# A change to a kernel

A Trainium2 kernel in raw Bass. Each change is traced through the code before it is run; then its result is given, and at the end why.

## The inputs

From the reference program:

~~~python
kernel_name = 'mk_xattn_seq_d1_seqx_r2_5494d4'
~~~

The reference program's inputs, by name, type and shape:

~~~text
x: float32 [8, 512, 512]
ctx_1024: float32 [8, 120, 512]
L0_xattn_Wq: float32 [512, 512]
L0_xattn_Wkv: float32 [1024, 512]
L0_xattn_Wo: float32 [512, 512]
L0_xattn_bo: float32 [512]
L0_xattn_ln_q_g: float32 [512]
L0_xattn_ln_q_b: float32 [512]
L0_xattn_ln_kv_g: float32 [512]
L0_xattn_ln_kv_b: float32 [512]
L0_xattn_W1: float32 [2048, 512]
L0_xattn_b1: float32 [2048]
L0_xattn_W2: float32 [512, 2048]
L0_xattn_b2: float32 [512]
~~~

## The kernel

This version passes the check below. Parts that the changes do not touch are left out, as marked.

~~~python
from contextlib import ExitStack
import concourse.bass as bass
from concourse import mybir
F32 = mybir.dt.float32
F32R = mybir.dt.float32r
ALU = mybir.AluOpType
ACT = mybir.ActivationFunctionType
AX = mybir.AxisListType
P = 128
B, NQ, D = 8, 512, 512
NK = 120
H, HD = 16, 32
DFF = 4 * D
KT = D // P
GH = P // HD
NG = H // GH
QT = NQ // P
FT = DFF // P
CB = 4
CHUNKS = B // CB
CTOK = CB * NK
SCALE = float(HD) ** -0.5
EPS = 1e-5
V_GQ, V_BQ, V_GK, V_BK, V_BO, V_B2, V_B1 = 0, KT, 2 * KT, 3 * KT, 4 * KT, 5 * KT, 6 * KT
NV = 6 * KT + FT
SLOTS = NG * QT
T_LAG = 5
PV_STEP = {9: 0, 14: 1, 1: 2, 5: 3}
OUT_STEP = {13: 0, 15: 1, 2: 2, 6: 3}
LN_SLOT = 0
LN_APPLY = 6
LNT_SLOT = 7
Q_NEXT = {13: 2, 14: 2, 15: 2}
Q_NOW = {0: 2, 1: 2, 2: 2, 3: 2, 4: 2}
WO_BEFORE = {5: 2, 6: 1, 7: 2, 8: 2, 9: 2, 10: 2, 11: 2, 12: 3}
Q_EVAC = {1: 1, 3: 2, 5: 3, 15: 0}
X2_EVAC = {8: 0, 10: 1, 12: 2, 13: 3}
X2_SPLIT = {8: 0, 9: 1, 10: 2, 11: 3}
LAST_W_HI, LAST_W_LO = {8: 0, 10: 1}, {12: 0, 14: 1}
TAIL_HIDDEN = {1: 0, 3: 1}
TAIL_SILU = {4: 0, 6: 1}
TAIL_H = {5: 0, 7: 1}
TAIL_W_HI, TAIL_W_LO = {5: 2, 8: 3}, {6: 2, 8: 3}
def units(table, step, skip=0):
    done = skip + sum(n for s, n in table.items() if s < step)
    return [divmod(done + j, KT) for j in range(table.get(step, 0))]
def cross_attention_block(nc, x, xT, ctx_in, wqT, wkT, wvT, woT, w1c, w2c, vecs, yT):
    k_scr = nc.dram_tensor("k_scratch", [B, P, NG, 2, NK], F32).ap()
    v_scr = nc.dram_tensor("v_scratch", [B, P, D], F32).ap()
    x2_scr = nc.dram_tensor("x2_scratch", [B, KT, P, NQ], F32).ap()
    with ExitStack() as outer:
        def sem(name):
            return outer.enter_context(nc.semaphore(name))
        vec = outer.enter_context(nc.sbuf_tensor("vec", [P, NV], F32))
        bank = [outer.enter_context(nc.psum_tensor(f"bank{i}", [P, 512], F32)) for i in range(8)]
        def placed(place, name, shape, dt=F32):
            return place.enter_context(nc.sbuf_tensor(name, shape, dt))
        def weights(m, place):
            return [placed(place, f"{n}_{m}", [P, 512], F32R) for n in ("w1_hi", "w1_lo", "w2_hi", "w2_lo")]
        ffn_w = [weights(0, outer)]
        early = ExitStack()
        def sb(name, shape, dt=F32):
            return early.enter_context(nc.sbuf_tensor(name, shape, dt))
        wk_hi, wk_lo = sb("wk_hi", [P, KT, D], F32R), sb("wk_lo", [P, KT, D], F32R)
        wv_hi, wv_lo = sb("wv_hi", [P, KT, D], F32R), sb("wv_lo", [P, KT, D], F32R)
        wq_hi, wq_lo = sb("wq_hi", [P, KT, D], F32R), sb("wq_lo", [P, KT, D], F32R)
        x_tok = sb("x_tok", [P, QT, D])
        xn_hi, xn_lo = sb("xn_hi", [P, KT, NQ], F32R), sb("xn_lo", [P, KT, NQ], F32R)
        q_hi, q_lo = sb("q_hi", [P, KT, NQ], F32R), sb("q_lo", [P, KT, NQ], F32R)
        k_diag = sb("k_diag", [P, NG, 2, GH * NK], F32R)
        wo_hi, wo_lo = sb("wo_hi", [P, KT, D], F32R), sb("wo_lo", [P, KT, D], F32R)
# ... lines 72 to 74 left out
        eps, var_eps, minus_half, rstd = (sb(n, [P, QT]) for n in ("eps", "var_eps", "minus_half", "rstd"))
        x_f = sb("x_f", [P, 2, NQ])
        o_hi, o_lo = sb("o_hi", [P, KT, NQ], F32R), sb("o_lo", [P, KT, NQ], F32R)
        k_out_hi, k_out_lo = sb("k_out_hi", [P, 2, CTOK], F32R), sb("k_out_lo", [P, 2, CTOK], F32R)
        v_now = sb("v_now", [P, D])
        probs = sb("probs", [P, 2, QT, GH * NK])
        probs_t = sb("probs_t", [P, 2 * GH, NQ])
# ... lines 82 to 89 left out
        def sl(name, shape, dt=F32):
            return late.enter_context(nc.sbuf_tensor(name, shape, dt))
        w_raw = sl("w_raw", [P, 2, 2, 512])
        x2_in = sl("x2_in", [P, KT, NQ])
        x2_hi, x2_lo = sl("x2_hi", [P, KT, NQ], F32R), sl("x2_lo", [P, KT, NQ], F32R)
        ffn_w += [weights(m, late) for m in range(1, 4)]
        h_f = sl("h_f", [P, 2, NQ])
        h_hi, h_lo = sl("h_hi", [P, 2, NQ], F32R), sl("h_lo", [P, 2, NQ], F32R)
        y_out = sl("y_out", [P, 2, NQ])
        Q_OVER = 7
        ffn_w += [weights(m, late) for m in range(4, Q_OVER)]
        x2_res = sl("x2_res", [P, KT, NQ])
        ffn_w += [weights(m, late) for m in range(Q_OVER, FT)]
        raw_a = xT_now
        raw_b = probs[:, :, :, :].rearrange("p a t n -> p (a t n)")[:, 0:KT * D].rearrange("p (k n) -> p k n", k=KT)
        ctx_tok = [probs_t[0:NK, c * CB:(c + 1) * CB, :] for c in range(CHUNKS)]
        cn = [(o_hi, o_lo), (q_hi, q_lo)]
        v_out = x2_out
        ln_bank, proj, s_bank, t_bank, o_bank = bank[0], bank[1:3], bank[3:5], bank[5:7], bank[7]
        acc2 = [bank[0], bank[7], bank[1], bank[2]]
        acc1 = bank[3:7]
        vec_loaded, ident_zero, ident_ready, consts_ready, k_zero = sem("vec_loaded"), sem("ident_zero"), sem("ident_ready"), sem("consts_ready"), sem("k_zero")
        ctx_loaded = [sem(f"ctx_loaded{c}") for c in range(CHUNKS)]
        x_loaded, xT_loaded, v_loaded = sem("x_loaded"), sem("xT_loaded"), sem("v_loaded")
        k_loaded = [sem("k01_loaded"), sem("k23_loaded")]
        w_loaded = {n: sem(f"w{n}_loaded") for n in "kvqo"}
        w_hi_done = {n: sem(f"w{n}_hi_done") for n in "kvqo"}
        w_lo_done = {n: sem(f"w{n}_lo_done") for n in "kvqo"}
        k_stored = [sem("k_stored0"), sem("k_stored1")]
        stored = [sem("stored0"), sem("stored1")]
        V_STORES = 16 * B // 2
        X2_STORES = V_STORES + 16 * B * KT // 2
        Y_STORES = X2_STORES + 16 * B * KT // 2
        stats_step, aggregated, var_done, rstd_done, ln_done = sem("stats_step"), sem("aggregated"), sem("var_done"), sem("rstd_done"), sem("ln_done")
        lnt_ready, xf_done, xhi_done, xn_ready = sem("lnt_ready"), sem("xf_done"), sem("xhi_done"), sem("xn_ready")
        k_mm, v_mm, q_mm, wo_mm = sem("k_mm"), sem("v_mm"), sem("q_mm"), sem("wo_mm")
        khi_done, k_evac, v_evac = sem("khi_done"), sem("k_evac"), sem("v_evac")
        qhi_done, q_ready, x2_evac = sem("qhi_done"), sem("q_ready"), sem("x2_evac")
# ... lines 128 to 133 left out
        FIRST, LAST, TAIL = 0, B - 1, B
        def is_at(i, n):
            return isinstance(i, int) and i == n
        def each_batch(eng, step):
            step(FIRST)
            with eng.Fori(1, LAST) as i:
                step(i)
            step(LAST)
            step(TAIL)
        block = outer.enter_context(nc.Block())
        @block.sync
        def _(sp):
            sp.dma_start(ctx_tok[0], ctx_in[0:CTOK, :].rearrange("(t p) d -> p t d", p=NK)).then_inc(ctx_loaded[0], 16)
            sp.dma_start(raw_a[:, :, :], wkT.rearrange("(k p) n -> p k n", p=P)).then_inc(w_loaded["k"], 16)
            sp.dma_start(vec[:, :], vecs).then_inc(vec_loaded, 16)
            sp.dma_start(ctx_tok[1], ctx_in[CTOK:2 * CTOK, :].rearrange("(t p) d -> p t d", p=NK)).then_inc(ctx_loaded[1], 16)
            sp.dma_start(raw_b, wvT.rearrange("(k p) n -> p k n", p=P)).then_inc(w_loaded["v"], 16)
            sp.dma_start(x_tok[:, :, :], x[0].rearrange("(t p) d -> p t d", p=P)).then_inc(x_loaded, 16)
            sp.wait_ge(w_lo_done["k"], 1)
            sp.dma_start(raw_a[:, :, :], wqT.rearrange("(k p) n -> p k n", p=P)).then_inc(w_loaded["q"], 16)
            sp.wait_ge(w_lo_done["v"], 1)
            sp.dma_start(raw_b, woT.rearrange("(k p) n -> p k n", p=P)).then_inc(w_loaded["o"], 16)
            for c in range(CHUNKS):
                for g in range(NG):
                    sp.wait_ge(k_evac, c * NG + g + 1)
                    for part, src in enumerate((k_out_hi, k_out_lo)):
                        sp.dma_start(k_scr[c * CB:(c + 1) * CB, :, g, part, :].rearrange("b p n -> p b n"),
                                     src[:, g % 2, :].bitcast(F32).rearrange("p (b n) -> p b n", b=CB)).then_inc(k_stored[g % 2], 16)
                for b in range(CB):
                    sp.wait_ge(v_evac, c * CB + b + 1)
                    sp.dma_start(v_scr[c * CB + b, 0:NK], v_out[0:NK, b % 2, :]).then_inc(stored[b % 2], 16)
            def load_k(b, half):
                groups = slice(2 * half, 2 * half + 2)
                for j in range(GH):
                    rows = slice(HD * j, HD * (j + 1))
                    sp.dma_start(k_diag[rows, groups, :, j * NK:(j + 1) * NK].bitcast(F32),
                                 k_scr[b, rows, groups, :, :]).then_inc(k_loaded[half], 16)
            for s in range(2):
                sp.wait_ge(k_stored[s], 16 * 2 * NG // 2 * CHUNKS)
                sp.wait_ge(stored[s], V_STORES)
            sp.wait_ge(k_zero, 1)
            load_k(0, 0)
            load_k(0, 1)
            def load_weights(m):
                if m >= 2:
                    sp.wait_ge(wlo2_done, m - 1)
                sp.dma_start(w_raw[:, m % 2, 0, :], w1c[m]).then_inc(wraw_loaded[m % 2], 16)
                sp.dma_start(w_raw[:, m % 2, 1, :], w2c[m]).then_inc(wraw_loaded[m % 2], 16)
            def batch(i):
                first, tail = is_at(i, FIRST), is_at(i, TAIL)
                if is_at(i, LAST):
                    for s in range(2):
                        sp.wait_ge(stored[s], V_STORES + 16 * KT // 2)
                    sp.dma_start(x2_in[:, :, :], x2_scr[0].rearrange("k p n -> p k n")).then_inc(x2_loaded, 16)
                    load_weights(0)
                    load_weights(1)
                if not tail and not is_at(i, LAST):
                    sp.wait_ge(lnt_ready, (i + CHUNKS + 1) * KT)
                    sp.dma_start(x_tok[:, :, :], x[i + 1].rearrange("(t p) d -> p t d", p=P)).then_inc(x_loaded, 16)
                if not first:
                    if not tail:
                        sp.wait_ge(s_ready, i * SLOTS)
                        load_k(i, 1)
                    sp.wait_ge(stored[1], V_STORES + 16 * KT // 2 * (i - 1))
                    sp.dma_start(xT_now[:, :, :], xT[i - 1]).then_inc(xT_loaded, 16)
                if not tail:
                    if not first:
                        sp.wait_ge(o_mm, i * NG)
                    sp.dma_start(v_now[0:NK, :], v_scr[i, 0:NK]).then_inc(v_loaded, 16)
                if not tail and not is_at(i, LAST):
                    sp.wait_ge(s_ready, i * SLOTS + 2 * QT)
                    load_k(i + 1, 0)
                if tail:
                    for m in range(2, 4):
                        load_weights(m)
                if not first:
                    for m in range(KT):
                        sp.wait_ge(x2_evac, (i - 1) * KT + m + 1)
                        sp.dma_start(x2_scr[i - 1, m], x2_out[:, m % 2, :]).then_inc(stored[m % 2], 16)
            sp.wait_ge(w_lo_done["q"], 1)
            each_batch(sp, batch)
            for m in range(4, FT):
                load_weights(m)
            for s in range(2):
                sp.wait_ge(stored[s], X2_STORES)
            sp.wait_ge(attn_done, 4)
            def keep_residual(b):
                sp.wait_ge(x2_split, (b + 1) * KT)
                sp.dma_start(x2_res[:, :, :], x2_in[:, :, :]).then_inc(res_ready, 16)
            def store_y(b):
                for m in range(KT):
                    sp.wait_ge(y_done, b * KT + m + 1)
                    sp.dma_start(yT[b, m], y_out[:, m % 2, :]).then_inc(stored[m % 2], 16)
            keep_residual(0)
            with sp.Fori(1, B) as b:
                sp.wait_ge(res_ready, 16 * b)
# ... lines 230 to 233 left out
            for s in range(2):
                sp.wait_ge(stored[s], Y_STORES)
        @block.gpsimd
        def _(pool):
            pool.memset(ident[:, :], 0.0).then_inc(ident_zero, 1)
            pool.wait_ge(ident_zero, 1)
            pool.affine_select(out=ident[:, :], in_=ident[:, :], compare_op=ALU.not_equal, fill=1.0, base=0,
                               pattern=[[-1, P]], channel_multiplier=1).then_inc(ident_ready, 1)
            pool.memset(k_diag[:, :, :, :].bitcast(F32), 0.0).then_inc(k_zero, 1)
            def inverse_deviation(rows, unit):
                pool.wait_ge(aggregated, unit + 1)
                pool.tensor_tensor(var_eps[0:rows, :], mean_var[0:rows, :, 1], eps[0:rows, :], ALU.add).then_inc(var_done, 1)
                pool.wait_ge(var_done, unit + 1)
                pool.tensor_tensor(rstd[0:rows, :], var_eps[0:rows, :], minus_half[0:rows, :], ALU.pow).then_inc(rstd_done, 1)
            pool.memset(eps[:, :], EPS).then_inc(consts_ready, 1)
            pool.memset(minus_half[:, :], -0.5).then_inc(consts_ready, 1)
            pool.wait_ge(consts_ready, 2)
            inverse_deviation(NK, 0)
            for n, raw, hi, lo in (("v", raw_b, wv_hi, wv_lo), ("q", raw_a, wq_hi, wq_lo), ("o", raw_b, wo_hi, wo_lo)):
                pool.wait_ge(w_loaded[n], 16)
                pool.wait_ge(w_hi_done[n], 1)
                pool.tensor_tensor(lo[:, :, :], raw[:, :, :], hi[:, :, :].bitcast(F32), ALU.subtract).then_inc(w_lo_done[n], 1)
                if n == "v":
                    inverse_deviation(NK, 1)
                if n == "q":
                    inverse_deviation(P, 2)
            def batch(i):
                if is_at(i, TAIL):
                    return
                for s in range(SLOTS):
                    g, t = divmod(s, QT)
                    pool.wait_ge(inv_done, i * SLOTS + s + 1)
                    p = probs[:, g % 2, t, :].rearrange("p (h n) -> p h n", h=GH)
                    inv = row_inv[:, g % 2, t * GH:(t + 1) * GH].unsqueeze(2).broadcast_to([P, GH, NK])
                    last = pool.tensor_tensor(p, p, inv, ALU.mult)
                    last.then_inc(norm_done, 1)
                    if s == LN_SLOT + QT and not is_at(i, LAST):
                        inverse_deviation(P, i + CHUNKS + 1)
                    k = s - LNT_SLOT - 1
                    if 0 <= k < KT and not is_at(i, LAST):
                        pool.wait_ge(xhi_done, (i + CHUNKS + 1) * KT + k + 1)
                        pool.tensor_tensor(xn_lo[:, k, :], x_f[:, k % 2, :], xn_hi[:, k, :].bitcast(F32), ALU.subtract).then_inc(xn_ready, 1)
            each_batch(pool, batch)
            pool.wait_ge(norm_done, B * SLOTS)
            pool.sem_inc(attn_done, 1)
        @block.tensor
        def _(pe):
            def product(out, hi, lo, moving_hi, moving_lo, start, stop):
                pe.matmul(out, hi, moving_hi, start=start, stop=False)
                pe.matmul(out, lo, moving_hi, start=False, stop=False)
                return pe.matmul(out, hi, moving_lo, start=False, stop=stop)
            def transposes(src, rows, unit, k):
                if is_at(k, 0) or k == 0:
                    pe.wait_ge(ln_done, unit + 1)
                if not (is_at(unit, 0) and k == 0):
                    pe.wait_ge(xf_done, unit * KT + k)
                for t in range(QT):
                    mm = pe.transpose(ln_bank[:, t * rows:(t + 1) * rows], src[:, t, k * P:(k + 1) * P], ident[0:rows, 0:rows])
                mm.then_inc(lnt_ready, 1)
            def q_unit(m, k):
                return product(proj[m % 2][:, :], wq_hi[:, k, m * P:(m + 1) * P], wq_lo[:, k, m * P:(m + 1) * P],
                               xn_hi[:, k, :], xn_lo[:, k, :], k == 0, k == KT - 1)
            pe.wait_ge(ident_ready, 1)
            for k in range(KT):
                transposes(ctx_tok[0], NK, 0, k)
            for c in range(CHUNKS):
                hi, lo = cn[c]
                following = (ctx_tok[1], NK) if c == 0 else (x_tok, P)
                if c == 0:
                    pe.wait_ge(w_lo_done["k"], 1)
                pe.wait_ge(xn_ready, (c + 1) * KT)
                for g in range(NG):
                    if c > 0 and g < 2:
                        pe.wait_ge(v_evac, (c - 1) * CB + 3 + g)
                    elif g >= 2:
                        pe.wait_ge(k_evac, c * NG + g - 1)
                    for k in range(KT):
                        mm = product(proj[g % 2][:, 0:CTOK], wk_hi[:, k, g * P:(g + 1) * P], wk_lo[:, k, g * P:(g + 1) * P],
                                     hi[:, k, 0:CTOK], lo[:, k, 0:CTOK], k == 0, k == KT - 1)
                    mm.then_inc(k_mm, 1)
                    transposes(*following, c + 1, g)
                if c == 0:
                    pe.wait_ge(w_lo_done["v"], 1)
                for b in range(CB):
                    if b < 2:
                        pe.wait_ge(k_evac, c * NG + 3 + b)
                    else:
                        pe.wait_ge(v_evac, c * CB + b - 1)
                    for k in range(KT):
                        tok = slice(b * NK, (b + 1) * NK)
                        mm = product(proj[b % 2][0:NK, :], hi[:, k, tok], lo[:, k, tok],
                                     wv_hi[:, k, :], wv_lo[:, k, :], k == 0, k == KT - 1)
                    mm.then_inc(v_mm, 1)
            pe.wait_ge(w_lo_done["q"], 1)
            pe.wait_ge(xn_ready, (CHUNKS + 1) * KT)
            pe.wait_ge(v_evac, CHUNKS * CB - 1)
            for k in range(KT):
                mm = q_unit(0, k)
            mm.then_inc(q_mm, 1)
            pe.wait_ge(v_evac, CHUNKS * CB)
            for m, k in units(Q_NEXT, max(Q_NEXT)):
                q_unit(m, k)
            def hidden_tile(b, m):
                w1_hi, w1_lo, _, _ = ffn_w[m]
                if is_at(b, 0):
                    pe.wait_ge(wlo2_done, m + 1)
                if not (is_at(b, 0) and m < 4):
                    pe.wait_ge(silu_done, b * FT + m - 3)
                for k in range(KT):
                    if m == 0:
                        pe.wait_ge(x2_split, b * KT + k + 1)
                    mm = product(acc1[m % 4][:, :], w1_hi[:, k * P:(k + 1) * P], w1_lo[:, k * P:(k + 1) * P],
                                 x2_hi[:, k, :], x2_lo[:, k, :], k == 0, k == KT - 1)
                mm.then_inc(f1_mm, 1)
            def batch(i):
                first, last, tail = is_at(i, FIRST), is_at(i, LAST), is_at(i, TAIL)
# ... lines 350 to 430 left out
            def ffn(b):
                first = is_at(b, 0)
                for m in range(FT + 1):
                    if m < FT and not (first and m < 2):
                        hidden_tile(b, m)
                    if m > 0:
                        f = m - 1
                        _, _, w2_hi, w2_lo = ffn_w[f]
                        pe.wait_ge(h_ready, b * FT + f + 1)
                        for o in range(KT):
                            if f == 0 and not first:
                                pe.wait_ge(y_done, (b - 1) * KT + o + 1)
                            elif f == 0 and o >= 2:
                                pe.wait_ge(x2_evac, B * KT - 3 + o)
                            mm = product(acc2[o][:, :], w2_hi[:, o * P:(o + 1) * P], w2_lo[:, o * P:(o + 1) * P],
                                         h_hi[:, f % 2, :], h_lo[:, f % 2, :], f == 0, f == FT - 1)
                            if f == FT - 1:
                                mm.then_inc(f2_mm, 1)
            ffn(0)
            with pe.Fori(1, B) as b:
                ffn(b)
        @block.scalar
        def _(act):
            for n, raw, hi in (("k", raw_a, wk_hi), ("v", raw_b, wv_hi), ("q", raw_a, wq_hi), ("o", raw_b, wo_hi)):
                def split(n=n, raw=raw, hi=hi):
                    act.wait_ge(w_loaded[n], 16)
                    act.activation(hi[:, :, :], raw[:, :, :], ACT.Copy).then_inc(w_hi_done[n], 1)
                if n in "kv":
                    split()
                if n == "q":
                    split()
                if n == "o":
                    split_o = split
            for c in range(CHUNKS):
                for g in range(NG):
                    act.wait_ge(k_mm, c * NG + g + 1)
                    if c * NG + g >= 2:
                        act.wait_ge(k_stored[g % 2], 32 * ((c * NG + g) // 2))
                    act.activation(k_out_hi[:, g % 2, :], proj[g % 2][:, 0:CTOK], ACT.Copy).then_inc(khi_done, 1)
                if c == 0:
                    split_o()
                for b in range(CB):
                    act.wait_ge(v_mm, c * CB + b + 1)
                    if c * CB + b >= 2:
                        act.wait_ge(stored[b % 2], 16 * ((c * CB + b) // 2))
                    act.activation(v_out[0:NK, b % 2, :], proj[b % 2][0:NK, :], ACT.Copy).then_inc(v_evac, 1)
            def q_out(m, of):
                act.wait_ge(q_mm, of * NG + m + 1)
                act.activation(q_hi[:, m, :], proj[m % 2][:, :], ACT.Copy, scale=SCALE).then_inc(qhi_done, 1)
            q_out(0, 0)
            act.wait_ge(w_lo_done["o"], 1)
            def split2(m):
                if m == Q_OVER:
                    act.wait_ge(attn_done, 4)
                act.wait_ge(wraw_loaded[m % 2], 32 * (m // 2 + 1))
                w1_hi, _, w2_hi, _ = ffn_w[m]
                act.activation(w1_hi[:, :], w_raw[:, m % 2, 0, :], ACT.Copy)
                act.activation(w2_hi[:, :], w_raw[:, m % 2, 1, :], ACT.Copy).then_inc(whi2_done, 1)
            def hidden(b, m):
                act.wait_ge(f1_mm, b * FT + m + 1)
                if not (is_at(b, 0) and m < 2):
                    act.wait_ge(h_ready, b * FT + m - 1)
                act.activation(h_f[:, m % 2, :], acc1[m % 4][:, :], ACT.Silu, bias=vec[:, V_B1 + m:V_B1 + m + 1]).then_inc(silu_done, 1)
            def batch(i):
                first, last, tail = is_at(i, FIRST), is_at(i, LAST), is_at(i, TAIL)
                for s in range(SLOTS):
                    g, t = divmod(s, QT)
                    n = i * SLOTS + s
                    if s in Q_EVAC and not tail:
                        if Q_EVAC[s] > 0:
                            q_out(Q_EVAC[s], i)
                        elif not last:
                            q_out(0, i + 1)
                    if s in OUT_STEP and not (first and OUT_STEP[s] > 1) and not (tail and OUT_STEP[s] < 2):
                        gg = OUT_STEP[s]
                        act.wait_ge(o_mm, i * NG + gg + 1 - (NG if gg > 1 else 0))
                        if gg == 0 and not first:
                            act.wait_ge(wo_mm, i * KT)
                        act.activation(o_hi[:, gg, :], o_bank[:, :], ACT.Copy).then_inc(ohi_done, 1)
                    if not tail:
                        act.wait_ge(max_done, n + 1)
                        if t == 0 and not (first and g < 2):
                            act.wait_ge(t_ready, n - 4)
                        for h in range(GH):
                            c = t * GH + h
                            e = act.activation(probs[:, g % 2, t, h * NK:(h + 1) * NK], s_bank[s % 2][:, h * NK:(h + 1) * NK], ACT.Exp,
                                               bias=neg_max[:, g % 2, c:c + 1], accum_out=row_sum[:, g % 2, c:c + 1])
                        e.then_inc(exp_done, 1)
                    if not (first and s < T_LAG) and not (tail and s >= T_LAG):
                        h = (s - T_LAG) % GH
                        gg = ((s - T_LAG) % SLOTS) // GH
                        act.wait_ge(t_ready, n - T_LAG + 1)
                        if h == 0 and not (first and gg < 2):
                            act.wait_ge(o_mm, i * NG + (s - T_LAG) // GH - 1)
                        act.activation(probs_t[0:NK, (gg % 2) * GH + h, :], t_bank[s % 2][0:NK, :], ACT.Copy).then_inc(pt_ready, 1)
                    if last and s in LAST_W_HI:
                        split2(LAST_W_HI[s])
                    if tail and s in TAIL_SILU:
                        hidden(0, TAIL_SILU[s])
                    if tail and s in TAIL_W_HI:
                        split2(TAIL_W_HI[s])
            each_batch(act, batch)
            act.wait_ge(ohi_done, B * NG)
            act.sem_inc(attn_done, 1)
            for m in range(2, FT):
# ... lines 536 to 542 left out
        def _(dve):
            def ln_stats(src, rows, t):
                dve.bn_stats(stats[0:rows, t, :], src[:, t, :]).then_inc(stats_step, 1)
            def ln_aggregate(rows):
                for t in range(QT):
                    ins = dve.bn_aggr(mean_var[0:rows, t, :], stats[0:rows, t, :])
                ins.then_inc(aggregated, 1)
            def ln_apply(src, rows, unit):
                dve.wait_ge(rstd_done, unit + 1)
                for t in range(QT):
                    ins = dve.tensor_scalar(src[:, t, :], src[:, t, :], mean_var[0:rows, t, 0:1], rstd[0:rows, t:t + 1],
                                            ALU.subtract, ALU.mult)
                ins.then_inc(ln_done, 1)
            def ln_out(unit, k, width, hi, lo, v_g, v_b):
                if not isinstance(unit, int) or unit > 0:
                    dve.wait_ge(xn_ready, unit * KT + k - 1)
                dve.wait_ge(lnt_ready, unit * KT + k + 1)
                dve.tensor_scalar(x_f[:, k % 2, 0:width], ln_bank[:, 0:width], vec[:, v_g + k:v_g + k + 1], vec[:, v_b + k:v_b + k + 1],
                                  ALU.mult, ALU.add).then_inc(xf_done, 1)
                dve.wait_ge(xf_done, unit * KT + k + 1)
                dve.tensor_copy(hi[:, k, 0:width], x_f[:, k % 2, 0:width]).then_inc(xhi_done, 1)
                if isinstance(unit, int) and unit <= CHUNKS:
                    dve.wait_ge(xhi_done, unit * KT + k + 1)
                    dve.tensor_tensor(lo[:, k, 0:width], x_f[:, k % 2, 0:width], hi[:, k, 0:width].bitcast(F32), ALU.subtract).then_inc(xn_ready, 1)
            def q_low(m, of):
                dve.wait_ge(qhi_done, of * NG + m + 1)
                dve.scalar_tensor_tensor(q_lo[:, m, :], proj[m % 2][:, :], SCALE, q_hi[:, m, :].bitcast(F32),
                                         ALU.mult, ALU.subtract).then_inc(q_ready, 1)
            dve.wait_ge(ctx_loaded[0], 16)
            for t in range(QT):
                ln_stats(ctx_tok[0], NK, t)
            dve.wait_ge(stats_step, QT)
            ln_aggregate(NK)
            ln_apply(ctx_tok[0], NK, 0)
            dve.wait_ge(w_hi_done["k"], 1)
            dve.tensor_tensor(wk_lo[:, :, :], raw_a[:, :, :], wk_hi[:, :, :].bitcast(F32), ALU.subtract).then_inc(w_lo_done["k"], 1)
            dve.wait_ge(vec_loaded, 16)
            for k in range(KT):
                ln_out(0, k, CTOK, *cn[0], V_GK, V_BK)
            dve.wait_ge(ctx_loaded[1], 16)
            for t in range(QT):
                ln_stats(ctx_tok[1], NK, t)
            dve.wait_ge(stats_step, 2 * QT)
            ln_aggregate(NK)
            ln_apply(ctx_tok[1], NK, 1)
            for c in range(CHUNKS):
                if c == 1:
                    dve.wait_ge(x_loaded, 16)
                for g in range(NG):
                    dve.wait_ge(khi_done, c * NG + g + 1)
                    dve.tensor_tensor(k_out_lo[:, g % 2, :], proj[g % 2][:, 0:CTOK], k_out_hi[:, g % 2, :].bitcast(F32),
                                      ALU.subtract).then_inc(k_evac, 1)
                    if c == 0:
                        ln_out(1, g, CTOK, *cn[1], V_GK, V_BK)
                    else:
                        ln_out(2, g, NQ, xn_hi, xn_lo, V_GQ, V_BQ)
                if c == 0:
                    dve.wait_ge(x_loaded, 16)
                    for t in range(QT):
                        ln_stats(x_tok, P, t)
                    dve.wait_ge(stats_step, 3 * QT)
                    ln_aggregate(P)
                    ln_apply(x_tok, P, 2)
            q_low(0, 0)
            def split2(m):
                dve.wait_ge(whi2_done, m + 1)
                w1_hi, w1_lo, w2_hi, w2_lo = ffn_w[m]
                dve.tensor_tensor(w1_lo[:, :], w_raw[:, m % 2, 0, :], w1_hi[:, :].bitcast(F32), ALU.subtract)
                dve.tensor_tensor(w2_lo[:, :], w_raw[:, m % 2, 1, :], w2_hi[:, :].bitcast(F32), ALU.subtract).then_inc(wlo2_done, 1)
            def split_x2(b, k):
                if k == 0:
                    dve.wait_ge(x2_loaded, 16 * (b + 1))
                    if not is_at(b, 0):
                        dve.wait_ge(f1_mm, b * FT)
                dve.tensor_copy(x2_hi[:, k, :], x2_in[:, k, :]).then_inc(x2hi_done, 1)
                dve.wait_ge(x2hi_done, b * KT + k + 1)
                dve.tensor_tensor(x2_lo[:, k, :], x2_in[:, k, :], x2_hi[:, k, :].bitcast(F32), ALU.subtract).then_inc(x2_split, 1)
            def hidden(b, m):
                dve.wait_ge(silu_done, b * FT + m + 1)
                dve.tensor_copy(h_hi[:, m % 2, :], h_f[:, m % 2, :]).then_inc(hhi_done, 1)
                dve.wait_ge(hhi_done, b * FT + m + 1)
                dve.tensor_tensor(h_lo[:, m % 2, :], h_f[:, m % 2, :], h_hi[:, m % 2, :].bitcast(F32), ALU.subtract).then_inc(h_ready, 1)
            def inverse(n, g, t):
                dve.wait_ge(exp_done, n + 1)
                c = slice(t * GH, (t + 1) * GH)
                dve.reciprocal(row_inv[:, g % 2, c], row_sum[:, g % 2, c]).then_inc(inv_done, 1)
            def batch(i):
                first, last, tail = is_at(i, FIRST), is_at(i, LAST), is_at(i, TAIL)
                for s in range(SLOTS):
# ... lines 632 to 664 left out
                    if not first and s in X2_EVAC:
# ... lines 666 to 670 left out
                        dve.scalar_tensor_tensor(x2_out[:, m % 2, :], proj[m % 2][:, :], vec[:, V_BO + m:V_BO + m + 1], xT_now[:, m, :],
                                                 ALU.add, ALU.add).then_inc(x2_evac, 1)
                    if last and s in X2_SPLIT:
                        split_x2(0, X2_SPLIT[s])
# ... lines 675 to 682 left out
            dve.sem_inc(attn_done, 2)
            def finish(b):
                dve.wait_ge(res_ready, 16 * (b + 1))
                for o in range(KT):
                    dve.wait_ge(f2_mm, b * KT + o + 1)
                    dve.wait_ge(stored[o % 2], X2_STORES + 16 * KT // 2 * b + 16 * (o // 2))
                    dve.scalar_tensor_tensor(y_out[:, o % 2, :], acc2[o][:, :], vec[:, V_B2 + o:V_B2 + o + 1], x2_res[:, o, :],
                                             ALU.add, ALU.add).then_inc(y_done, 1)
            for m in range(2, FT):
                hidden(0, m)
# ... lines 693 to 701 left out
def kernel(**inputs):
# ... lines 703 to 706 left out
    def cols(v):
        return v.reshape(-1, P).T
# ... lines 709 to 723 left out
    args = [nc.dram_tensor(n, v.shape, mybir.dt.from_np(v.dtype), kind="ExternalInput").ap() for n, v in arrays.items()]
    args.append(nc.dram_tensor("out_y", (B, KT, P, NQ), F32, kind="ExternalOutput").ap())
# ... lines 726 to 729 left out
~~~

## The check

Each version is built for the chip and then run in the instruction-level simulator with its race detector on. The run must end, and the outputs must be finite and agree with the reference within bounds. A version can fail by a data race, a semaphore race, a deadlock, NaN or inf, wrong values, a read of memory that it has not written, or a refusal by the build. The simulator fills memory that was never written with NaN and refuses most reads of bytes that still belong to an earlier tile.

## Change 1, to the kernel above

~~~diff
--- before.py
+++ after.py
@@ -75,7 +75,6 @@
         eps, var_eps, minus_half, rstd = (sb(n, [P, QT]) for n in ("eps", "var_eps", "minus_half", "rstd"))
         x_f = sb("x_f", [P, 2, NQ])
         o_hi, o_lo = sb("o_hi", [P, KT, NQ], F32R), sb("o_lo", [P, KT, NQ], F32R)
-        k_out_hi, k_out_lo = sb("k_out_hi", [P, 2, CTOK], F32R), sb("k_out_lo", [P, 2, CTOK], F32R)
         v_now = sb("v_now", [P, D])
         probs = sb("probs", [P, 2, QT, GH * NK])
         probs_t = sb("probs_t", [P, 2 * GH, NQ])
@@ -95,27 +94,30 @@
         ffn_w += [weights(m, late) for m in range(1, 4)]
         h_f = sl("h_f", [P, 2, NQ])
         h_hi, h_lo = sl("h_hi", [P, 2, NQ], F32R), sl("h_lo", [P, 2, NQ], F32R)
-        y_out = sl("y_out", [P, 2, NQ])
         Q_OVER = 7
         ffn_w += [weights(m, late) for m in range(4, Q_OVER)]
         x2_res = sl("x2_res", [P, KT, NQ])
         ffn_w += [weights(m, late) for m in range(Q_OVER, FT)]
+        y_out = w_raw[:, :, :, :].rearrange("p a b n -> p (a b) n")
         raw_a = xT_now
         raw_b = probs[:, :, :, :].rearrange("p a t n -> p (a t n)")[:, 0:KT * D].rearrange("p (k n) -> p k n", k=KT)
         ctx_tok = [probs_t[0:NK, c * CB:(c + 1) * CB, :] for c in range(CHUNKS)]
-        cn = [(o_hi, o_lo), (q_hi, q_lo)]
+        cn = [(q_hi, q_lo), (o_hi, o_lo)]
+        k_out = [(xn_hi, xn_lo), (probs_t[:, 0:NG, :].bitcast(F32R), probs_t[:, NG:2 * NG, :].bitcast(F32R))]
         v_out = x2_out
+        k_bank, v_bank = [bank[1], bank[2], bank[3], bank[4]], bank[5:7]
         ln_bank, proj, s_bank, t_bank, o_bank = bank[0], bank[1:3], bank[3:5], bank[5:7], bank[7]
         acc2 = [bank[0], bank[7], bank[1], bank[2]]
         acc1 = bank[3:7]
         vec_loaded, ident_zero, ident_ready, consts_ready, k_zero = sem("vec_loaded"), sem("ident_zero"), sem("ident_ready"), sem("consts_ready"), sem("k_zero")
-        ctx_loaded = [sem(f"ctx_loaded{c}") for c in range(CHUNKS)]
+        ctx0_loaded, ctx1_loaded = [sem(f"ctx0_loaded{t}") for t in range(CB)], sem("ctx1_loaded")
         x_loaded, xT_loaded, v_loaded = sem("x_loaded"), sem("xT_loaded"), sem("v_loaded")
         k_loaded = [sem("k01_loaded"), sem("k23_loaded")]
         w_loaded = {n: sem(f"w{n}_loaded") for n in "kvqo"}
         w_hi_done = {n: sem(f"w{n}_hi_done") for n in "kvqo"}
         w_lo_done = {n: sem(f"w{n}_lo_done") for n in "kvqo"}
-        k_stored = [sem("k_stored0"), sem("k_stored1")]
+        k_stored = [sem(f"k_stored{c}") for c in range(CHUNKS)]
+        K_STORES = 16 * 2 * NG
         stored = [sem("stored0"), sem("stored1")]
         V_STORES = 16 * B // 2
         X2_STORES = V_STORES + 16 * B * KT // 2
@@ -143,37 +145,40 @@
         block = outer.enter_context(nc.Block())
         @block.sync
         def _(sp):
-            sp.dma_start(ctx_tok[0], ctx_in[0:CTOK, :].rearrange("(t p) d -> p t d", p=NK)).then_inc(ctx_loaded[0], 16)
+            for t in range(CB):
+                sp.dma_start(ctx_tok[0][:, t, :], ctx_in[t * NK:(t + 1) * NK, :]).then_inc(ctx0_loaded[t], 16)
             sp.dma_start(raw_a[:, :, :], wkT.rearrange("(k p) n -> p k n", p=P)).then_inc(w_loaded["k"], 16)
             sp.dma_start(vec[:, :], vecs).then_inc(vec_loaded, 16)
-            sp.dma_start(ctx_tok[1], ctx_in[CTOK:2 * CTOK, :].rearrange("(t p) d -> p t d", p=NK)).then_inc(ctx_loaded[1], 16)
             sp.dma_start(raw_b, wvT.rearrange("(k p) n -> p k n", p=P)).then_inc(w_loaded["v"], 16)
+            sp.dma_start(ctx_tok[1], ctx_in[CTOK:2 * CTOK, :].rearrange("(t p) d -> p t d", p=NK)).then_inc(ctx1_loaded, 16)
             sp.dma_start(x_tok[:, :, :], x[0].rearrange("(t p) d -> p t d", p=P)).then_inc(x_loaded, 16)
-            sp.wait_ge(w_lo_done["k"], 1)
+            sp.wait_ge(w_lo_done["k"], KT)
             sp.dma_start(raw_a[:, :, :], wqT.rearrange("(k p) n -> p k n", p=P)).then_inc(w_loaded["q"], 16)
             sp.wait_ge(w_lo_done["v"], 1)
             sp.dma_start(raw_b, woT.rearrange("(k p) n -> p k n", p=P)).then_inc(w_loaded["o"], 16)
-            for c in range(CHUNKS):
-                for g in range(NG):
-                    sp.wait_ge(k_evac, c * NG + g + 1)
-                    for part, src in enumerate((k_out_hi, k_out_lo)):
-                        sp.dma_start(k_scr[c * CB:(c + 1) * CB, :, g, part, :].rearrange("b p n -> p b n"),
-                                     src[:, g % 2, :].bitcast(F32).rearrange("p (b n) -> p b n", b=CB)).then_inc(k_stored[g % 2], 16)
-                for b in range(CB):
-                    sp.wait_ge(v_evac, c * CB + b + 1)
-                    sp.dma_start(v_scr[c * CB + b, 0:NK], v_out[0:NK, b % 2, :]).then_inc(stored[b % 2], 16)
             def load_k(b, half):
                 groups = slice(2 * half, 2 * half + 2)
                 for j in range(GH):
                     rows = slice(HD * j, HD * (j + 1))
                     sp.dma_start(k_diag[rows, groups, :, j * NK:(j + 1) * NK].bitcast(F32),
                                  k_scr[b, rows, groups, :, :]).then_inc(k_loaded[half], 16)
+            for c in range(CHUNKS):
+                for g in range(NG):
+                    sp.wait_ge(k_evac, c * NG + g + 1)
+                    for part, src in enumerate(k_out[c]):
+                        sp.dma_start(k_scr[c * CB:(c + 1) * CB, :, g, part, :].rearrange("b p n -> p b n"),
+                                     src[:, g, 0:CTOK].bitcast(F32).rearrange("p (b n) -> p b n", b=CB)).then_inc(k_stored[c], 16)
+                for b in range(CB):
+                    sp.wait_ge(v_evac, c * CB + b + 1)
+                    sp.dma_start(v_scr[c * CB + b, 0:NK], v_out[0:NK, b % 2, :]).then_inc(stored[b % 2], 16)
+                if c == 0:
+                    sp.wait_ge(k_stored[0], K_STORES)
+                    sp.wait_ge(k_zero, 1)
+                    load_k(0, 0)
+                    load_k(0, 1)
+            sp.wait_ge(k_stored[1], K_STORES)
             for s in range(2):
-                sp.wait_ge(k_stored[s], 16 * 2 * NG // 2 * CHUNKS)
                 sp.wait_ge(stored[s], V_STORES)
-            sp.wait_ge(k_zero, 1)
-            load_k(0, 0)
-            load_k(0, 1)
             def load_weights(m):
                 if m >= 2:
                     sp.wait_ge(wlo2_done, m - 1)
@@ -223,7 +228,7 @@
             def store_y(b):
                 for m in range(KT):
                     sp.wait_ge(y_done, b * KT + m + 1)
-                    sp.dma_start(yT[b, m], y_out[:, m % 2, :]).then_inc(stored[m % 2], 16)
+                    sp.dma_start(yT[b, m], y_out[:, m, :]).then_inc(stored[m % 2], 16)
             keep_residual(0)
             with sp.Fori(1, B) as b:
                 sp.wait_ge(res_ready, 16 * b)
@@ -249,14 +254,15 @@
             pool.memset(minus_half[:, :], -0.5).then_inc(consts_ready, 1)
             pool.wait_ge(consts_ready, 2)
             inverse_deviation(NK, 0)
+            for k in range(KT):
+                pool.wait_ge(w_hi_done["k"], k + 1)
+                pool.tensor_tensor(wk_lo[:, k, :], raw_a[:, k, :], wk_hi[:, k, :].bitcast(F32), ALU.subtract).then_inc(w_lo_done["k"], 1)
             for n, raw, hi, lo in (("v", raw_b, wv_hi, wv_lo), ("q", raw_a, wq_hi, wq_lo), ("o", raw_b, wo_hi, wo_lo)):
-                pool.wait_ge(w_loaded[n], 16)
                 pool.wait_ge(w_hi_done[n], 1)
                 pool.tensor_tensor(lo[:, :, :], raw[:, :, :], hi[:, :, :].bitcast(F32), ALU.subtract).then_inc(w_lo_done[n], 1)
                 if n == "v":
                     inverse_deviation(NK, 1)
-                if n == "q":
-                    inverse_deviation(P, 2)
+            inverse_deviation(P, 2)
             def batch(i):
                 if is_at(i, TAIL):
                     return
@@ -294,43 +300,49 @@
                 return product(proj[m % 2][:, :], wq_hi[:, k, m * P:(m + 1) * P], wq_lo[:, k, m * P:(m + 1) * P],
                                xn_hi[:, k, :], xn_lo[:, k, :], k == 0, k == KT - 1)
             pe.wait_ge(ident_ready, 1)
-            for k in range(KT):
-                transposes(ctx_tok[0], NK, 0, k)
-            for c in range(CHUNKS):
+            def k_units(c, k):
                 hi, lo = cn[c]
-                following = (ctx_tok[1], NK) if c == 0 else (x_tok, P)
-                if c == 0:
-                    pe.wait_ge(w_lo_done["k"], 1)
-                pe.wait_ge(xn_ready, (c + 1) * KT)
                 for g in range(NG):
-                    if c > 0 and g < 2:
-                        pe.wait_ge(v_evac, (c - 1) * CB + 3 + g)
-                    elif g >= 2:
-                        pe.wait_ge(k_evac, c * NG + g - 1)
-                    for k in range(KT):
-                        mm = product(proj[g % 2][:, 0:CTOK], wk_hi[:, k, g * P:(g + 1) * P], wk_lo[:, k, g * P:(g + 1) * P],
-                                     hi[:, k, 0:CTOK], lo[:, k, 0:CTOK], k == 0, k == KT - 1)
-                    mm.then_inc(k_mm, 1)
-                    transposes(*following, c + 1, g)
-                if c == 0:
-                    pe.wait_ge(w_lo_done["v"], 1)
-                for b in range(CB):
-                    if b < 2:
-                        pe.wait_ge(k_evac, c * NG + 3 + b)
-                    else:
-                        pe.wait_ge(v_evac, c * CB + b - 1)
-                    for k in range(KT):
-                        tok = slice(b * NK, (b + 1) * NK)
-                        mm = product(proj[b % 2][0:NK, :], hi[:, k, tok], lo[:, k, tok],
-                                     wv_hi[:, k, :], wv_lo[:, k, :], k == 0, k == KT - 1)
-                    mm.then_inc(v_mm, 1)
+                    mm = product(k_bank[g][:, 0:CTOK], wk_hi[:, k, g * P:(g + 1) * P], wk_lo[:, k, g * P:(g + 1) * P],
+                                 hi[:, k, 0:CTOK], lo[:, k, 0:CTOK], k == 0, k == KT - 1)
+                    if k == KT - 1:
+                        mm.then_inc(k_mm, 1)
+            def v_tile(c, b):
+                hi, lo = cn[c]
+                n = c * CB + b
+                if n >= 2:
+                    pe.wait_ge(v_evac, n - 1)
+                tok = slice(b * NK, (b + 1) * NK)
+                for k in range(KT):
+                    mm = product(v_bank[b % 2][0:NK, :], hi[:, k, tok], lo[:, k, tok],
+                                 wv_hi[:, k, :], wv_lo[:, k, :], k == 0, k == KT - 1)
+                mm.then_inc(v_mm, 1)
+            transposes(ctx_tok[0], NK, 0, 0)
+            for k in range(KT):
+                if k + 1 < KT:
+                    transposes(ctx_tok[0], NK, 0, k + 1)
+                pe.wait_ge(w_lo_done["k"], k + 1)
+                pe.wait_ge(xn_ready, k + 1)
+                k_units(0, k)
+            pe.wait_ge(w_lo_done["v"], 1)
+            for b in range(CB):
+                v_tile(0, b)
+                transposes(ctx_tok[1], NK, 1, b)
+            pe.wait_ge(k_evac, NG)
+            for k in range(KT):
+                pe.wait_ge(xn_ready, KT + k + 1)
+                k_units(1, k)
+                transposes(x_tok, P, 2, k)
+            for b in range(2):
+                v_tile(1, b)
             pe.wait_ge(w_lo_done["q"], 1)
             pe.wait_ge(xn_ready, (CHUNKS + 1) * KT)
-            pe.wait_ge(v_evac, CHUNKS * CB - 1)
+            pe.wait_ge(k_evac, CHUNKS * NG)
             for k in range(KT):
                 mm = q_unit(0, k)
             mm.then_inc(q_mm, 1)
-            pe.wait_ge(v_evac, CHUNKS * CB)
+            for b in range(2, CB):
+                v_tile(1, b)
             for m, k in units(Q_NEXT, max(Q_NEXT)):
                 q_unit(m, k)
             def hidden_tile(b, m):
@@ -451,33 +463,40 @@
                 ffn(b)
         @block.scalar
         def _(act):
-            for n, raw, hi in (("k", raw_a, wk_hi), ("v", raw_b, wv_hi), ("q", raw_a, wq_hi), ("o", raw_b, wo_hi)):
-                def split(n=n, raw=raw, hi=hi):
-                    act.wait_ge(w_loaded[n], 16)
-                    act.activation(hi[:, :, :], raw[:, :, :], ACT.Copy).then_inc(w_hi_done[n], 1)
-                if n in "kv":
-                    split()
-                if n == "q":
-                    split()
-                if n == "o":
-                    split_o = split
+            def split(n, raw, hi):
+                act.wait_ge(w_loaded[n], 16)
+                act.activation(hi[:, :, :], raw[:, :, :], ACT.Copy).then_inc(w_hi_done[n], 1)
+            act.wait_ge(w_loaded["k"], 16)
+            for k in range(KT):
+                act.activation(wk_hi[:, k, :], raw_a[:, k, :], ACT.Copy).then_inc(w_hi_done["k"], 1)
+            act.wait_ge(vec_loaded, 16)
+            for k in range(KT):
+                if k >= 2:
+                    act.wait_ge(xn_ready, k - 1)
+                act.wait_ge(lnt_ready, k + 1)
+                act.activation(x_f[:, k % 2, 0:CTOK], ln_bank[:, 0:CTOK], ACT.Identity, scale=vec[:, V_GK + k:V_GK + k + 1],
+                               bias=vec[:, V_BK + k:V_BK + k + 1]).then_inc(xf_done, 1)
+            split("v", raw_b, wv_hi)
+            split("q", raw_a, wq_hi)
+            def v_out_tile(n):
+                act.wait_ge(v_mm, n + 1)
+                if n >= 2:
+                    act.wait_ge(stored[n % 2], 16 * (n // 2))
+                act.activation(v_out[0:NK, n % 2, :], v_bank[n % 2][0:NK, :], ACT.Copy).then_inc(v_evac, 1)
             for c in range(CHUNKS):
                 for g in range(NG):
                     act.wait_ge(k_mm, c * NG + g + 1)
-                    if c * NG + g >= 2:
-                        act.wait_ge(k_stored[g % 2], 32 * ((c * NG + g) // 2))
-                    act.activation(k_out_hi[:, g % 2, :], proj[g % 2][:, 0:CTOK], ACT.Copy).then_inc(khi_done, 1)
+                    act.activation(k_out[c][0][:, g, 0:CTOK], k_bank[g][:, 0:CTOK], ACT.Copy).then_inc(khi_done, 1)
                 if c == 0:
-                    split_o()
-                for b in range(CB):
-                    act.wait_ge(v_mm, c * CB + b + 1)
-                    if c * CB + b >= 2:
-                        act.wait_ge(stored[b % 2], 16 * ((c * CB + b) // 2))
-                    act.activation(v_out[0:NK, b % 2, :], proj[b % 2][0:NK, :], ACT.Copy).then_inc(v_evac, 1)
+                    split("o", raw_b, wo_hi)
+                for b in range(CB if c == 0 else 2):
+                    v_out_tile(c * CB + b)
             def q_out(m, of):
                 act.wait_ge(q_mm, of * NG + m + 1)
                 act.activation(q_hi[:, m, :], proj[m % 2][:, :], ACT.Copy, scale=SCALE).then_inc(qhi_done, 1)
             q_out(0, 0)
+            for b in range(2, CB):
+                v_out_tile(CB + b)
             act.wait_ge(w_lo_done["o"], 1)
             def split2(m):
                 if m == Q_OVER:
@@ -522,6 +541,8 @@
                         act.wait_ge(t_ready, n - T_LAG + 1)
                         if h == 0 and not (first and gg < 2):
                             act.wait_ge(o_mm, i * NG + (s - T_LAG) // GH - 1)
+                        if first and s == T_LAG:
+                            act.wait_ge(k_stored[1], K_STORES)
                         act.activation(probs_t[0:NK, (gg % 2) * GH + h, :], t_bank[s % 2][0:NK, :], ACT.Copy).then_inc(pt_ready, 1)
                     if last and s in LAST_W_HI:
                         split2(LAST_W_HI[s])
@@ -554,11 +575,11 @@
                                             ALU.subtract, ALU.mult)
                 ins.then_inc(ln_done, 1)
             def ln_out(unit, k, width, hi, lo, v_g, v_b):
-                if not isinstance(unit, int) or unit > 0:
+                if not is_at(unit, 0):
                     dve.wait_ge(xn_ready, unit * KT + k - 1)
-                dve.wait_ge(lnt_ready, unit * KT + k + 1)
-                dve.tensor_scalar(x_f[:, k % 2, 0:width], ln_bank[:, 0:width], vec[:, v_g + k:v_g + k + 1], vec[:, v_b + k:v_b + k + 1],
-                                  ALU.mult, ALU.add).then_inc(xf_done, 1)
+                    dve.wait_ge(lnt_ready, unit * KT + k + 1)
+                    dve.tensor_scalar(x_f[:, k % 2, 0:width], ln_bank[:, 0:width], vec[:, v_g + k:v_g + k + 1], vec[:, v_b + k:v_b + k + 1],
+                                      ALU.mult, ALU.add).then_inc(xf_done, 1)
                 dve.wait_ge(xf_done, unit * KT + k + 1)
                 dve.tensor_copy(hi[:, k, 0:width], x_f[:, k % 2, 0:width]).then_inc(xhi_done, 1)
                 if isinstance(unit, int) and unit <= CHUNKS:
@@ -568,41 +589,37 @@
                 dve.wait_ge(qhi_done, of * NG + m + 1)
                 dve.scalar_tensor_tensor(q_lo[:, m, :], proj[m % 2][:, :], SCALE, q_hi[:, m, :].bitcast(F32),
                                          ALU.mult, ALU.subtract).then_inc(q_ready, 1)
-            dve.wait_ge(ctx_loaded[0], 16)
+            def normalise(src, rows, unit):
+                dve.wait_ge(stats_step, (unit + 1) * QT)
+                ln_aggregate(rows)
+                ln_apply(src, rows, unit)
+            def k_low(c):
+                for g in range(NG):
+                    dve.wait_ge(khi_done, c * NG + g + 1)
+                    dve.tensor_tensor(k_out[c][1][:, g, 0:CTOK], k_bank[g][:, 0:CTOK], k_out[c][0][:, g, 0:CTOK].bitcast(F32),
+                                      ALU.subtract).then_inc(k_evac, 1)
             for t in range(QT):
+                dve.wait_ge(ctx0_loaded[t], 16)
                 ln_stats(ctx_tok[0], NK, t)
-            dve.wait_ge(stats_step, QT)
-            ln_aggregate(NK)
-            ln_apply(ctx_tok[0], NK, 0)
-            dve.wait_ge(w_hi_done["k"], 1)
-            dve.tensor_tensor(wk_lo[:, :, :], raw_a[:, :, :], wk_hi[:, :, :].bitcast(F32), ALU.subtract).then_inc(w_lo_done["k"], 1)
-            dve.wait_ge(vec_loaded, 16)
+            normalise(ctx_tok[0], NK, 0)
             for k in range(KT):
                 ln_out(0, k, CTOK, *cn[0], V_GK, V_BK)
-            dve.wait_ge(ctx_loaded[1], 16)
+            dve.wait_ge(ctx1_loaded, 16)
             for t in range(QT):
                 ln_stats(ctx_tok[1], NK, t)
-            dve.wait_ge(stats_step, 2 * QT)
-            ln_aggregate(NK)
-            ln_apply(ctx_tok[1], NK, 1)
-            for c in range(CHUNKS):
-                if c == 1:
-                    dve.wait_ge(x_loaded, 16)
-                for g in range(NG):
-                    dve.wait_ge(khi_done, c * NG + g + 1)
-                    dve.tensor_tensor(k_out_lo[:, g % 2, :], proj[g % 2][:, 0:CTOK], k_out_hi[:, g % 2, :].bitcast(F32),
-                                      ALU.subtract).then_inc(k_evac, 1)
-                    if c == 0:
-                        ln_out(1, g, CTOK, *cn[1], V_GK, V_BK)
-                    else:
-                        ln_out(2, g, NQ, xn_hi, xn_lo, V_GQ, V_BQ)
-                if c == 0:
-                    dve.wait_ge(x_loaded, 16)
-                    for t in range(QT):
-                        ln_stats(x_tok, P, t)
-                    dve.wait_ge(stats_step, 3 * QT)
-                    ln_aggregate(P)
-                    ln_apply(x_tok, P, 2)
+            normalise(ctx_tok[1], NK, 1)
+            k_low(0)
+            dve.wait_ge(vec_loaded, 16)
+            for k in range(KT):
+                ln_out(1, k, CTOK, *cn[1], V_GK, V_BK)
+            dve.wait_ge(x_loaded, 16)
+            for t in range(QT):
+                ln_stats(x_tok, P, t)
+            normalise(x_tok, P, 2)
+            dve.wait_ge(k_stored[0], K_STORES)
+            for k in range(KT):
+                ln_out(2, k, NQ, xn_hi, xn_lo, V_GQ, V_BQ)
+            k_low(1)
             q_low(0, 0)
             def split2(m):
                 dve.wait_ge(whi2_done, m + 1)
@@ -683,10 +700,11 @@
             dve.sem_inc(attn_done, 2)
             def finish(b):
                 dve.wait_ge(res_ready, 16 * (b + 1))
+                for s in range(2):
+                    dve.wait_ge(stored[s], X2_STORES + 16 * KT // 2 * b)
                 for o in range(KT):
                     dve.wait_ge(f2_mm, b * KT + o + 1)
-                    dve.wait_ge(stored[o % 2], X2_STORES + 16 * KT // 2 * b + 16 * (o // 2))
-                    dve.scalar_tensor_tensor(y_out[:, o % 2, :], acc2[o][:, :], vec[:, V_B2 + o:V_B2 + o + 1], x2_res[:, o, :],
+                    dve.scalar_tensor_tensor(y_out[:, o, :], acc2[o][:, :], vec[:, V_B2 + o:V_B2 + o + 1], x2_res[:, o, :],
                                              ALU.add, ALU.add).then_inc(y_done, 1)
             for m in range(2, FT):
                 hidden(0, m)
~~~

### Trace

1. Hunks in order.
- `k_out_hi, k_out_lo` leave the early SBUF area; `y_out` becomes a view of `w_raw`; `cn` swaps to `(q_hi, q_lo)` then `(o_hi, o_lo)`.
- `k_out` is `(xn_hi, xn_lo)` for chunk 0 and the two halves of `probs_t` for chunk 1. `k_bank` is banks 1 to 4, `v_bank` banks 5 and 6.
- Semaphores: `ctx0_loaded[t]`, `ctx1_loaded`, `k_stored` per chunk, `K_STORES`.
- sync: four ctx0 loads, K stores per group, early `load_k(0, ·)`, `y_out[:, m, :]`.
- gpsimd: per-k `wk_lo`, a `w_loaded` wait removed, `inverse_deviation(P, 2)` moved last.
- tensor: K accumulated k-outer over four banks, `v_tile`, transposes interleaved.
- scalar: unit 0 of `x_f`, per-k `wk_hi`, `v_out_tile`, a `k_stored[1]` wait at `T_LAG`.
- vector: `ln_out`, `normalise`, `k_low`, `finish`.

2. SBUF layout. Space shrinks, but late tiles move. In KiB from the early base: wk 0-16, wv 16-32, wq 32-48, x_tok 48-56, xn 56-72, q 72-88, k_diag 88-103, wo 103-119. Assuming late starts at that base (lines 82 to 89 are partly left out), late is w_raw 0-8, x2_in 8-16, x2_hi/lo 16-32, weights 1-3 32-56, h tiles 56-68, weights 4-6 at 68-92 (were 72-96), x2_res 92-100, weights 7-15 100-172 (were 104-176). Do weights 4-6 now hit something live? They cover xn_lo's end, q and part of k_diag, all finished with the last scores, and these splits come after the tail batch. Weights 7 on wait `attn_done` 4, as does `x2_res`. The end of `probs_t` moves from at least 179.5 to at least 172, while late ends at 172, so what follows it stays clear.

3. Loads and weights. Each `ctx0_loaded[t]` has one DMA and reaches 16 before `ln_stats` of that t. ACT waits `w_loaded["k"]` 16 and raises `w_hi_done["k"]` to 1..4; Pool waits k+1 and raises `w_lo_done["k"]` to 4; sync waits `KT` before reloading `raw_a`. The removed Pool wait on `w_loaded[n]` is covered: `w_hi_done[n]` follows ACT's own wait on it. `vec` is awaited by ACT, and by DVE before `ln_out(1, ...)`; unit 0 on DVE no longer reads it.

4. Unit 0 of `x_f` is shared by ACT and DVE. At k=0, PE sends `lnt_ready` 1, ACT writes slot 0 (`xf_done` 1), DVE makes hi and lo (`xn_ready` 1). At k=2, ACT waits `xn_ready` 1, so slot 0 is free; at k=3 it waits 2. PE waits `xf_done` k before rewriting bank 0. DVE increments `xf_done` only in unit 1, after itself waiting for 4, so the two incrementers are ordered. `ACT.Identity` with [P,1] scale and bias is legal: the Trainium skill's ScalarE page gives both as per-partition pointer operands.

5. Does the start deadlock? DVE unit 0 needs `rstd_done` 1, which Pool gives before wk. PE `k_units(0, 3)` needs `xn_ready` 4 and `w_lo_done["k"]` 4; both come. ACT `split("q")` needs sync's reload after that 4. ACT then writes `k_out[0]`, and `split("o")` needs the reload after `w_lo_done["v"]`, which Pool raises before blocking on `aggregated` 2. DVE reaches that in `normalise(ctx_tok[1], NK, 1)` and then `k_low(0)`. PE `v_tile(0, 2)` waits `v_evac` 1, after `split_o`'s replacement; `transposes(ctx_tok[1], NK, 1, 1)` waits `xf_done` 5, from `ln_out(1, 0)`. `inverse_deviation(P, 2)` follows the "o" split, which ACT has already made possible. In chunk 1, PE at k=0 takes `xn_ready` 5, then waits `ln_done` 3, which needs only the four earlier transposes of unit 1. At k=1, `xf_done` 9 comes from `ln_out(2, 0)`. No cycle appears.

6. `k_out[0]` in xn. ACT writes `xn_hi[:, g, 0:480]`, DVE the low part after `khi_done`. Sync issues 2 × 4 DMAs of 16 each, 128 = `K_STORES`. DVE waits `k_stored[0]` 128 before `ln_out(2, ...)`. That full count needs all stores, so neither overwrite nor ambiguous semaphore remains. `load_k(0, ·)` reads batch 0 of chunk 0 after the same count and `k_zero`.

7. `k_out[1]` in `probs_t`. `ctx_tok[0]` occupies slots 0-3, `ctx_tok[1]` slots 4-7. ACT writes 0-3 after `k_mm` 5 and up, which PE reaches after the transposes of units 0 and 1; DVE's writes to 4-7 follow `khi_done`. The rows 0-127 are fully written before the store. The next writer is the `probs_t` copy in batch 0, first at s = 5, guarded by `act.wait_ge(k_stored[1], K_STORES)`. Those stores need `k_evac` 8 and the chunk's `v_evac`, all before ACT's batch, so the wait ends.

8. PSUM. Four K groups are open together, one per bank, so the Trainium skill's warning on `first_mm` clearing a shared bank does not apply. Chunk 1 rewrites banks 1-4 after `k_evac` 4. `q_unit(0, ·)` uses bank 1 and the pre-issued units (1,0) and (1,1) bank 2, after `k_evac` 8, which also frees banks 3 and 4 for scores. V tiles: n=2 waits `v_evac` 1, n=4 waits 3, n=7 waits 6, each the previous use of that bank. Can batch 0's transposes into banks 5 and 6 overtake `v_out_tile(6)` or `(7)`? PE's wait is left out; yet transposing normalized probabilities depends on `exp_done`, and ACT's exp follows both evacuations in its strict FIFO.

9. The swapped `cn`. q_out(0, 0) writes `q_hi[:, 0, :]` while PE may run `v_tile(1, 2)`. That reads `cn[1]`, now `o_hi/o_lo`. Chunk 0's readers of q precede `q_mm` 1 on PE. ACT first writes `o_hi` after `o_mm` 1, behind the last V tile on PE.

10. V stores. `v_out_tile(4)` waits `stored[0]` 32, two stores; the third waits for tile 4 itself. Both semaphores end at 64 = `V_STORES`. Sync waits these and `k_stored[1]` before batch loads of V and later K.

11. `y_out` over `w_raw`. The merged view has four slots of 512. `finish(0)` waits `f2_mm` 1, which needs hidden tile 15 and so `wlo2_done` 16; that follows `whi2_done` 16 and the last loads. For b, `stored[s]` must reach `X2_STORES + 32*b`, exactly two stores per b on each semaphore, with the next ones issued only after `y_done`. All four slots are therefore free before reuse.

12. No fault was found. The riskiest access is chunk 1's K staged in `probs_t`, closed by the `k_stored[1]` wait at `T_LAG`; next is bank 5/6 reuse, whose PE wait is unseen but follows from data dependence. The forecast is a pass.

Verdict before the run: it passes the check (chance of passing: 86 in 100).

### Result

The version passed the check.

## Why change 1 passed

A near version failed with a data race:

~~~text
RaceCondition: Single-core race (core 0)
WRITE(q_hi) without proper synchronization with prior op READ(q_hi) which is PE instruction #231, but this WRITE is only synchronized with PE instructions through #228.
Prior Instruction I-875 :  PE Matmult out=[dt.float32@bank5_set:[[512, 120], [1, 512]]] in=[dt.float32r@wv_lo_set:[[2048, 128], [1, 512]], dt.float32r@q_hi_set+240:[[2048, 128], [1, 120]]] start_tensor_calc=False stop_tensor_calc=False tile_size=(128, 128) tile_position=(0, 0) 
[cut]
~~~

From that version to this one:

~~~diff
--- before.py
+++ after.py
@@ -103,6 +103,6 @@
         raw_b = probs[:, :, :, :].rearrange("p a t n -> p (a t n)")[:, 0:KT * D].rearrange("p (k n) -> p k n", k=KT)
         ctx_tok = [probs_t[0:NK, c * CB:(c + 1) * CB, :] for c in range(CHUNKS)]
-        cn = [(o_hi, o_lo), (q_hi, q_lo)]
-        k_out = [(xn_hi, xn_lo), (o_hi, o_lo)]
+        cn = [(q_hi, q_lo), (o_hi, o_lo)]
+        k_out = [(xn_hi, xn_lo), (probs_t[:, 0:NG, :].bitcast(F32R), probs_t[:, NG:2 * NG, :].bitcast(F32R))]
         v_out = x2_out
         k_bank, v_bank = [bank[1], bank[2], bank[3], bank[4]], bank[5:7]
@@ -523,6 +523,4 @@
                     if s in OUT_STEP and not (first and OUT_STEP[s] > 1) and not (tail and OUT_STEP[s] < 2):
                         gg = OUT_STEP[s]
-                        if first and gg == 0:
-                            act.wait_ge(k_stored[1], K_STORES)
                         act.wait_ge(o_mm, i * NG + gg + 1 - (NG if gg > 1 else 0))
                         if gg == 0 and not first:
@@ -544,4 +542,6 @@
                         if h == 0 and not (first and gg < 2):
                             act.wait_ge(o_mm, i * NG + (s - T_LAG) // GH - 1)
+                        if first and s == T_LAG:
+                            act.wait_ge(k_stored[1], K_STORES)
                         act.activation(probs_t[0:NK, (gg % 2) * GH + h, :], t_bank[s % 2][0:NK, :], ACT.Copy).then_inc(pt_ready, 1)
                     if last and s in LAST_W_HI:
~~~

The easiest place to break was the overlap of `v_tile(1, 2)` and `v_tile(1, 3)` with the query output. PE issues both tiles after `mm.then_inc(q_mm, 1)`, while `q_out(0, 0)` waits only `q_mm` 1 before writing `q_hi[:, 0, :]`. That count covers matmuls up to the query unit and none of the later V tiles.

What keeps this right is `cn = [(q_hi, q_lo), (o_hi, o_lo)]`. Chunk 1's normalised context is now in `o_hi`/`o_lo`. The readers of `q_hi`/`q_lo` belong to chunk 0 and precede `q_mm` 1 on PE. ACT writes `o_hi` only after `o_mm`, which comes later on PE.

The near version had `cn[1] = (q_hi, q_lo)`. Its message names the prior read: bank 5, `wv_lo`, `q_hi` offset 240. With 120 tokens per batch, 240 is b = 2, and `v_bank[0]` is bank 5, so the read is `v_tile(1, 2)` at k = 0. The write is synchronized only through PE #228, while the read is #231. The message's visible part does not print the writing instruction; `q_out(0, 0)` is likely.

The deciding rule comes from code and message: a count raised before a read does not order a write after that read. In the kernel before the change, `pe.wait_ge(v_evac, CHUNKS * CB - 1)` stood ahead of the query unit, and all V tiles were issued before it.

On a chip. No chip run of this version is shown, and a pass in the simulator leaves that open.

The trace in hindsight. The forecast was right. Step 9 decided it: V tiles after the query unit read `cn[1]`, now `o_hi/o_lo`.

Step 4 is false in "only in unit 1": by `if not is_at(unit, 0)`, DVE increments `xf_done` in every unit from 1 on; the order that the step argues still holds.

Step 5 is false in "needs only the four earlier transposes of unit 1": `ln_done` 3 also needs `x_loaded`, `stats_step` 12, `rstd_done` 3 and, through `k_low(0)`, `khi_done` 4. All are reachable.

Step 7 is false in "Those stores need `k_evac` 8 and the chunk's `v_evac`": sync issues chunk 1's K stores before its `v_evac` waits for that chunk; they need chunk 0's `v_evac` 4.

Step 2 assumed the late base, and step 8 rested on an unseen PE wait. The pass shows only that the simulator found no fault in either place; it confirms neither the base nor the wait.

To carry over. When matmuls are moved behind the one that raises a semaphore, check every writer waiting on that count against the buffers those later matmuls read, especially when a scratch alias such as `cn` shares the writer's buffer.
